# A change to a kernel

A Trainium2 kernel in Tile. Each change is traced through the code before it is run; then its result is given, and at the end why.

## The inputs

From the reference program:

~~~python
kernel_name = 'mk_macaron_d1_jaxref_r8_1e36f4'
~~~

The reference program's inputs, by name, type and shape:

~~~text
L0_attn_x: float32 [8, 512, 128]
L0_attn_Q: float32 [16, 64, 128]
L0_attn_K: float32 [16, 64, 128]
L0_attn_VO: float32 [16, 128, 128]
L0_ffn_qweights: int32 [6, 128, 128]
L0_ffn_scales: float32 [6, 128, 8]
L0_ffn_biases: float32 [6, 128]
L0_ffn_lora_a: float32 [6, 32, 128]
L0_ffn_lora_b: float32 [6, 128, 32]
L0_ffn_ln_gamma: float32 [3, 128]
L0_ffn_ln_beta: float32 [3, 128]
~~~

## The kernel

This version passes the check below.

~~~python
import math
from contextlib import ExitStack
import concourse.bass as bass
import concourse.tile as tile
from concourse import mybir
from concourse.bass import ts
from concourse.masks import make_identity
from concourse._compat import with_exitstack
F32 = mybir.dt.float32
I32 = mybir.dt.int32
AF = mybir.ActivationFunctionType
ALU = mybir.AluOpType
AX = mybir.AxisListType
@with_exitstack
def kernel_body(
    ctx: ExitStack,
    tc: tile.TileContext,
    x: bass.AP,
    wq: bass.AP,
    wk: bass.AP,
    vo: bass.AP,
    qweights: bass.AP,
    scales: bass.AP,
    biases: bass.AP,
    lora_a: bass.AP,
    lora_b: bass.AP,
    ln_gamma: bass.AP,
    ln_beta: bass.AP,
    out: bass.AP,
):
    nc = tc.nc
    B, T, D = x.shape
    H, R, _ = wq.shape
    NL = qweights.shape[0]
    NB = NL // 2
    NG = scales.shape[2]
    GROUP = D // NG
    LR = lora_a.shape[1]
    P = 128
    NC = T // P
    Q4 = P // 32
    EPS = 1e-5
    HP = H // 2
    SUP = 32.0
    assert 2 * R == P and H % 2 == 0
    assert D == P and T == NC * P == 512
    const = ctx.enter_context(tc.tile_pool(name="const", bufs=1))
    work = ctx.enter_context(tc.tile_pool(name="work", bufs=3))
    small = ctx.enter_context(tc.tile_pool(name="small", bufs=8))
    psum = ctx.enter_context(tc.tile_pool(name="psum", bufs=1, space=bass.MemoryType.PSUM))
    def bank(name, tag):
        return psum.tile([P, NC, P], F32, tag=tag, name=name, bufs=1)
    ident = const.tile([P, P], F32, name="ident")
    make_identity(nc, ident)
    mhalf = const.tile([P, NC], F32, name="mhalf")
    nc.gpsimd.memset(mhalf, -0.5)
    vecs = const.tile([P, D], F32, name="vecs")
    nc.gpsimd.memset(vecs, 0.0)
    dummy = const.tile([P, 4], F32, name="dummy")
    nc.gpsimd.memset(dummy, 0.0)
    xs = [const.tile([P, NC, D], F32, name=f"x{b}") for b in range(B)]
    def load_x(b):
        nc.sync.dma_start(out=xs[b], in_=x[b].rearrange("(p c) d -> p c d", c=NC))
    q_i = const.tile([P, NL, D], I32, name="q_i")
    qk_sb = work.tile([P, 2, HP, D], F32, tag="eT", name="qk_sb", bufs=2)
    q_sb, k_sb = qk_sb[:, 0, :, :], qk_sb[:, 1, :, :]
    sc = const.tile([P, NL, NG], F32, name="sc")
    la = const.tile([LR, NL, D], F32, name="la")
    lb = const.tile([P, NL, LR], F32, name="lb")
    bias_bc = const.tile([P, NB, D], F32, name="bias_bc")
    vo_sb = const.tile([P, H, D], F32, name="vo_sb")
    groups = [(0, 2), (2, NL)]
    def load_q(l0, l1):
        nc.scalar.dma_start(
            out=q_i[:, l0:l1, :], in_=qweights.rearrange("l o d -> o l d")[:, l0:l1, :]
        )
    load_x(0)
    nc.scalar.dma_start(out=sc, in_=scales.rearrange("l o g -> o l g"))
    load_q(*groups[0])
    nc.sync.dma_start(out=lb, in_=lora_b.rearrange("l o r -> o l r"))
    nc.sync.dma_start(out=la, in_=lora_a.rearrange("l r d -> r l d"))
    load_q(*groups[1])
    nc.sync.dma_start(out=vecs[0:NL, :], in_=biases)
    nc.sync.dma_start(out=vecs[NL : NL + NB, :], in_=ln_gamma)
    nc.sync.dma_start(out=vecs[NL + NB : NL + 2 * NB, :], in_=ln_beta)
    nc.sync.dma_start(out=q_sb, in_=wq.rearrange("(g two) r d -> (two r) g d", two=2))
    nc.sync.dma_start(out=k_sb, in_=wk.rearrange("(g two) r d -> (two r) g d", two=2))
    nc.scalar.dma_start(
        out=bias_bc,
        in_=biases.rearrange("(k two) d -> two k d", two=2)[0].partition_broadcast(P),
    )
    load_x(1)
    load_x(2)
    nc.sync.dma_start(out=vo_sb, in_=vo.rearrange("h d e -> d h e"))
    for b in range(3, B):
        load_x(b)
    tasks = []
    def at(t, fn, *args):
        tasks.append((t, len(tasks), fn, args))
    def run_tasks():
        for _, _, fn, args in sorted(tasks, key=lambda x: x[:2]):
            fn(*args)
        tasks.clear()
    block = nc.cur_bb.bb.instructions
    begin = len(block)
    def table(fn):
        nc.scalar.activation(dummy[:, 0:1], dummy[:, 1:2], fn)
    warm = {}
    def busy(n):
        for _ in range(n):
            nc.tensor.transpose(warm["p"], ident, ident)
    def idle_bank(tag):
        if tag == "scores":
            p = psum.tile([P, 2, T], F32, tag=tag, name=f"warm_{tag}", bufs=2)
            warm["p"] = p[:, 0, :P]
        else:
            warm["p"] = bank(f"warm_{tag}", tag)[:, 0, :]
    cols = const.tile([P, NL + 2 * NB], F32, name="cols")
    ncol = NL + 2 * NB
    beta_at = NL + NB
    def columns():
        pt = bank("pt_cols", "g1")
        nc.tensor.transpose(pt[:, 0, :ncol], vecs[:ncol, :], ident[:ncol, :ncol])
        nc.scalar.copy(cols, pt[:, 0, :ncol])
    w = const.tile([P, NL, NG, GROUP], F32, name="w")
    wf = w.rearrange("p l g k -> p l (g k)")
    lbT = const.tile([LR, NL, P], F32, name="lbT")
    wT = const.tile([P, NL, P], F32, name="wT")
    class Weights:
        def __init__(self, l0, l1):
            self.l0, self.l1, self.n = l0, l1, l1 - l0
        def dequantized(self):
            l = slice(self.l0, self.l1)
            nc.vector.tensor_scalar(wf[:, l, :], q_i[:, l, :], 1.0 / 7.5, -1.0, ALU.mult, ALU.add)
            nc.vector.tensor_tensor(
                w[:, l], w[:, l],
                sc[:, l, :].unsqueeze(3).to_broadcast([P, self.n, NG, GROUP]), ALU.mult,
            )
        def lora_turn(self):
            self.pt = pt = bank(f"pt_lb{self.l0}", "acc1")
            for l in range(self.n):
                nc.tensor.transpose(pt[:LR, l, :], lb[:, self.l0 + l, :], ident)
        def lora_keep(self):
            nc.vector.tensor_copy(lbT[:, self.l0 : self.l1, :], self.pt[:LR, : self.n, :])
        def lora(self):
            self.pl = bank(f"pl{self.l0}", "acc1")
            for l in range(self.n):
                nc.tensor.matmul(
                    self.pl[:, l, :], lhsT=lbT[:, self.l0 + l, :], rhs=la[:, self.l0 + l, :],
                    start=True, stop=True,
                )
        def add(self):
            l = slice(self.l0, self.l1)
            nc.vector.tensor_tensor(wf[:, l, :], wf[:, l, :], self.pl[:, : self.n, :], ALU.add)
        def turn(self):
            pt = bank(f"pt_w{self.l0}", "acc1")
            for l in range(self.n):
                nc.tensor.transpose(pt[:, l, :], wf[:, self.l0 + l, :], ident)
            nc.scalar.copy(wT[:, self.l0 : self.l1, :], pt[:, : self.n, :])
    qT_w = const.tile([P, HP, P], F32, name="qT_w")
    kT_w = const.tile([P, HP, P], F32, name="kT_w")
    def projection_weights(src, dst, g0, scale, nm, t, t_keep):
        def turn():
            pt = bank(f"pt_{nm}{g0}", "acc1")
            for j in range(NC):
                nc.tensor.transpose(pt[:, j, :], src[:, g0 + j, :], ident)
            at_keep.append(pt)
        at_keep = []
        at(t, turn)
        at(t_keep, lambda: nc.scalar.mul(dst[:, g0 : g0 + NC, :], at_keep[0], scale))
    def transposed(src, name, tag):
        n = src.shape[1]
        p = bank(name, tag)
        for c in range(n):
            nc.tensor.transpose(p[:, c, :], src[:, c, :], ident)
        return p[:, :n, :]
    class Norm:
        def __init__(self, src, name, tag):
            self.src, self.name, self.tag = src, name, tag
        def stats(self):
            n = self.n = self.src.shape[1]
            st = small.tile([P, NC, 6], F32, tag="st", name=f"st_{self.name}")
            self.mv = small.tile([P, NC, 2], F32, tag="mv", name=f"mv_{self.name}")
            for c in range(n):
                nc.vector.bn_stats(out=st[:, c, :], in_=self.src[:, c, :])
            for c in range(n):
                nc.vector.bn_aggr(out=self.mv[:, c, :], in_=st[:, c, :])
        def root(self):
            n = self.n
            self.rstd = rstd = small.tile([P, NC], F32, tag="rstd", name=f"rstd_{self.name}")
            nc.gpsimd.tensor_scalar(rstd[:, :n], self.mv[:, :n, 1], EPS, None, ALU.add)
            nc.gpsimd.tensor_tensor(rstd[:, :n], rstd[:, :n], mhalf[:, :n], ALU.pow)
        def scale(self):
            z = work.tile([P, NC, D], F32, tag="z", name=f"z_{self.name}")
            for c in range(self.n):
                nc.vector.tensor_scalar(
                    z[:, c, :], self.src[:, c, :], self.mv[:, c, 0:1],
                    self.rstd[:, c : c + 1],
                    ALU.subtract, ALU.mult,
                )
            self.z = z[:, : self.n, :]
        def turn(self):
            self.p = transposed(self.z, f"p_{self.name}", self.tag)
    hTs = {}
    class Block:
        def __init__(self, f, k, b, tag):
            self.k, self.b, self.tag, self.name = k, b, tag, f"{f}_{k}_{b}"
        def first(self):
            self.py = bank(f"py{self.name}", self.tag)
            for c in range(NC):
                nc.tensor.matmul(
                    self.py[:, c, :], lhsT=hTs[self.b][:, c, :], rhs=wT[:, 2 * self.k, :],
                    start=True, stop=True,
                )
        def biased(self):
            y = work.tile([P, NC, D], F32, tag="y", name=f"y{self.name}")
            nc.vector.tensor_tensor(
                y, self.py, bias_bc[:, self.k, :].unsqueeze(1).to_broadcast([P, NC, D]), ALU.add
            )
            self.norm = Norm(y, self.name, self.tag)
            self.norm.stats()
        def root(self):
            self.norm.root()
        def scale(self):
            self.norm.scale()
        def turn(self):
            self.norm.turn()
        def gelu(self):
            k = self.k
            self.aT = work.tile([P, NC, P], F32, tag="aT", name=f"aT{self.name}")
            nc.scalar.activation(
                self.aT, self.norm.p, AF.Gelu,
                bias=cols[:, beta_at + k : beta_at + k + 1],
                scale=cols[:, NL + k : NL + k + 1],
            )
        def second(self):
            self.po = bank(f"po{self.name}", self.tag)
            nc.tensor.matmul(
                self.po, lhsT=wT[:, 2 * self.k + 1, :], rhs=self.aT, start=True, stop=True
            )
        def add(self):
            i = 2 * self.k + 1
            nc.vector.scalar_tensor_tensor(
                hTs[self.b], self.po, cols[:, i : i + 1], hTs[self.b], ALU.add, ALU.add
            )
    def ffn_start(n, f, b):
        hTs[b] = work.tile([P, NC, P], F32, tag="hT", name=f"hT{f}_{b}", bufs=4)
        nc.scalar.copy(hTs[b], n.p)
    def ffn_add(f, b, tag):
        ph = transposed(hTs[b], f"ph{f}_{b}", tag)
        nc.vector.scalar_tensor_tensor(xs[b], ph, 0.5, xs[b], ALU.mult, ALU.add)
        if f == 1:
            store(b)
    class Part:
        def __init__(self, f, b, c0, c1, tag):
            self.b, self.c = b, slice(c0, c1)
            self.n, self.tag, self.name = c1 - c0, tag, f"{f}_{b}_{c0}"
        def norm(self, src, kind):
            self.nm = Norm(src, f"{kind}{self.name}", self.tag)
            self.nm.stats()
        def root(self):
            self.nm.root()
        def scale(self):
            self.nm.scale()
        def turn(self):
            self.nm.turn()
        def start(self):
            h = work.tile([P, NC, P], F32, tag="hT", name=f"hT{self.name}", bufs=4)
            self.hT = h[:, : self.n, :]
            nc.scalar.copy(self.hT, self.nm.p)
        def bias(self, k):
            h = psum.tile([P, 2, T], F32, tag="scores", name=f"py{k}_{self.name}", bufs=2)
            self.py = h[:, 0, : self.n * D].rearrange("p (c d) -> p c d", c=self.n)
            nc.tensor.matmul(
                self.py, lhsT=ident[:, 2 * k : 2 * k + 1].to_broadcast([P, P]),
                rhs=vecs.unsqueeze(1).to_broadcast([P, self.n, D]),
                start=True, stop=False,
            )
        def first(self, k):
            for c in range(self.n):
                nc.tensor.matmul(
                    self.py[:, c, :], lhsT=self.hT[:, c, :], rhs=wT[:, 2 * k, :],
                    start=False, stop=c == self.n - 1,
                )
        def block_norm(self, k):
            self.norm(self.py, f"b{k}_")
        def gelu(self, k):
            a = work.tile([P, NC, P], F32, tag="aT", name=f"aT{k}_{self.name}")
            self.aT = a[:, : self.n, :]
            nc.scalar.activation(
                self.aT, self.nm.p, AF.Gelu,
                bias=cols[:, beta_at + k : beta_at + k + 1],
                scale=cols[:, NL + k : NL + k + 1],
            )
        def second(self, k):
            self.po = bank(f"po{k}_{self.name}", self.tag)[:, : self.n, :]
            nc.tensor.matmul(
                self.po, lhsT=wT[:, 2 * k + 1, :], rhs=self.aT, start=True, stop=True
            )
        def add(self, k):
            i = 2 * k + 1
            nc.vector.scalar_tensor_tensor(
                self.hT, self.po, cols[:, i : i + 1], self.hT, ALU.add, ALU.add
            )
        def end(self):
            self.ph = transposed(self.hT, f"ph{self.name}", self.tag)
        def sum(self):
            x = xs[self.b][:, self.c, :]
            nc.vector.scalar_tensor_tensor(x, self.ph, 0.5, x, ALU.mult, ALU.add)
    def lay_parts(f, b, times, t_block, lag, idle, then):
        HB, LAG = 5.5, 2.55
        for i in range(2):
            m = Part(f, b, 2 * i, 2 * i + 2, f"g{i}")
            for t, fn in zip(times[i], (
                lambda m=m: (m.norm(xs[b][:, m.c, :], "n"), m.root()), m.scale, m.turn, m.start,
                lambda m=m: m.bias(0),
            )):
                at(t, fn)
            for k in range(NB):
                t = t_block + HB * k + (0, lag if k == 0 else LAG)[i]
                at(t, m.first, k)
                at(t + 0.6, m.block_norm, k)
                at(t + 1.3, m.root)
                at(t + 2.5, m.scale)
                at(t + 3.0, m.turn)
                at(t + 3.6, m.gelu, k)
                at(t + 4.25, m.second, k)
                if k + 1 < NB:
                    at(t + 4.3, m.bias, k + 1)
                at(t + 5.0, m.add, k)
                if i == 0:
                    for dt, n in ((0.6, 3), (2.0, 2), (3.4, idle[k]), (4.9, 2)):
                        at(t + dt, busy, n)
            t = t_block + HB * NB + LAG * i
            at(t, m.end)
            at(t + 0.4, m.sum)
            then(m, t)
    class Unit:
        def __init__(self, f, b):
            self.f, self.b, self.tag = f, b, f"g{f}"
            self.n = Norm(xs[b], f"n{f}_{b}", self.tag)
        def lay_start(self, times, tag=None):
            if tag:
                self.tag = self.n.tag = tag
            for at_n, (fn, *args) in zip(times, (
                (self.n.stats,), (self.n.root,), (self.n.scale,), (self.n.turn,),
                (ffn_start, self.n, self.f, self.b),
            )):
                at(at_n, fn, *args)
        def lay_block(self, k, t, i, first=None):
            m = Block(self.f, k, self.b, self.tag)
            u, d, r, z, p, g = first or (
                t + 24.5 + 0.8 * i, t + 25.4 + 1.5 * i, t + 27.0 + 1.5 * i, t + 29.5 + i,
                t + 31.3 + 0.4 * i, t + 31.9 + 0.05 * i,
            )
            at(u, m.first)
            at(d, m.biased)
            at(r, m.root)
            at(z, m.scale)
            at(p, m.turn)
            at(g, m.gelu)
            t += 0 if first else SUP
            at(t + 21.0 + 0.9 * i, m.second)
            at(t + 22.0 + 0.8 * i, m.add)
        def lay_end(self, t, i):
            at(t + 24.5 + 0.8 * i, ffn_add, self.f, self.b, self.tag)
    xTs, accs, part_of = {}, {}, {}
    def lay_attn_input(b, t):
        n = Norm(xs[b], f"an{b}", "g0")
        def keep():
            xTs[b] = work.tile([P, NC, P], F32, tag="xT", name=f"axT{b}", bufs=2)
            nc.scalar.copy(xTs[b], n.p)
        at(t - SUP + 29.9, n.stats)
        at(t - 0.5, n.root)
        at(t + 3.6, n.scale)
        at(t + 17.6, n.turn)
        at(t + 18.4, keep)
    T_SCORES = (0.2, 1.05, 5.35, 6.2, 10.5, 11.35, 15.65, 16.5)
    T_MAX = (1.15, 2.3, 6.3, 7.45, 11.45, 12.6, 16.6, 17.75)
    T_EXP = (2.4, 3.8, 7.6, 9.0, 12.7, 14.1, 17.9, 20.3)
    T_INV = (3.9, 5.3, 8.65, 10.3, 14.15, 15.4, 20.1, 21.8)
    T_POOL = (4.0, 5.4, 9.2, 10.4, 14.2, 15.5, 20.1, 21.8)
    T_ACT = (5.3, 5.9, 10.4, 11.0, 15.5, 16.1, 21.8, 22.4)
    T_TURN = (8.7, 10.4, 14.2, 15.5, 18.9, 20.2, 23.6, 28.4)
    class Pair:
        def __init__(self, n):
            self.n, self.b, self.g = n, n // HP, n % HP
            self.name = f"{self.b}_{self.g}"
            self.last = n == B * HP - 1
        def qk_tile(self):
            self.qk = work.tile([P, 2, T], F32, tag="qk", name=f"qk{self.name}", bufs=2)
        def project(self, i, tag):
            if i == 0:
                self.qk_tile()
            self.pg = bank(f"p{'qk'[i]}{self.name}", tag)
            nc.tensor.matmul(
                self.pg, lhsT=(qT_w, kT_w)[i][:, self.g, :], rhs=xTs[self.b],
                start=True, stop=True,
            )
            pg = self.pg
            return lambda: nc.scalar.copy(self.qk[:, i, :], pg.rearrange("p c q -> p (c q)"))
        def lay_project(self, i, tag, t, t_keep):
            done = []
            at(t, lambda: done.append(self.project(i, tag)))
            at(t_keep, lambda: done[0]())
        def project_both(self):
            self.qk_tile()
            self.pg = psum.tile([P, 2, T], F32, tag="scores", name=f"pqk{self.name}", bufs=2)
            for i in range(2):
                nc.tensor.matmul(
                    self.pg[:, i, :], lhsT=(qT_w, kT_w)[i][:, self.g, :], rhs=xTs[self.b],
                    start=True, stop=True,
                )
        def keep_both(self):
            nc.scalar.copy(self.qk, self.pg)
        def project_part(self, j, i, tag):
            pg = bank(f"p{'qk'[j]}{self.name}_{i}", tag)[:, :2, :]
            nc.tensor.matmul(
                pg, lhsT=(qT_w, kT_w)[j][:, self.g, :], rhs=xTs[self.b][:, 2 * i : 2 * i + 2, :],
                start=True, stop=True,
            )
            nc.scalar.copy(self.qk[:, j, ts(i, T // 2)], pg.rearrange("p c q -> p (c q)"))
        def v_tile(self):
            self.v = work.tile([P, NC, 2, D], F32, tag="v", name=f"v{self.name}", bufs=2)
        def value(self, p, c):
            nc.tensor.matmul(
                p, lhsT=xTs[self.b][:, c, :], rhs=vo_sb[:, 2 * self.g : 2 * self.g + 2, :],
                start=True, stop=True,
            )
        def values(self):
            self.v_tile()
            self.pv = psum.tile([P, NC, 2, D], F32, tag="scores", name=f"pv{self.name}", bufs=2)
            for c in range(NC):
                self.value(self.pv[:, c, :, :], c)
        def keep_values(self):
            nc.scalar.copy(self.v, self.pv)
        def lay_half_values(self, i, tag, t, t_keep):
            p = []
            def products():
                if i == 0:
                    self.v_tile()
                p.append(bank(f"pv{self.name}_{i}", tag))
                for c in range(2):
                    self.value(p[0][:, 2 * c : 2 * c + 2, :], 2 * i + c)
            at(t, products)
            at(t_keep, lambda: nc.scalar.copy(
                self.v[:, 2 * i : 2 * i + 2, :, :].rearrange("p c h d -> p (c h) d"), p[0]
            ))
        def scores(self, c):
            if c == 0:
                self.nm = small.tile([P, NC, 2], F32, tag="nm", name=f"nm{self.name}")
                self.den = small.tile([P, NC, 2], F32, tag="den", name=f"den{self.name}")
                self.rden = small.tile([P, NC, 2], F32, tag="rden", name=f"rden{self.name}")
                self.ps, self.e = {}, {}
            ps = psum.tile([P, 2, T], F32, tag="scores", name=f"ps{self.name}_{c}", bufs=2)
            for j in range(2):
                rows = slice(j * R, (j + 1) * R)
                nc.tensor.matmul(
                    ps[:, j, :], lhsT=self.qk[rows, 0, ts(c, P)], rhs=self.qk[rows, 1, :],
                    start=True, stop=True,
                )
            self.ps[c] = ps
        def maxima(self, c):
            nc.vector.tensor_reduce(self.nm[:, c, :], self.ps[c], AX.X, ALU.max, negate=True)
        def exps(self, c):
            e = work.tile([P, 2, T], F32, tag="e", name=f"e{self.name}_{c}", bufs=4)
            for j in range(2):
                nc.scalar.activation(
                    e[:, j, :], self.ps[c][:, j, :], AF.Exp,
                    bias=self.nm[:, c, j : j + 1], accum_out=self.den[:, c, j : j + 1],
                )
            self.e[c] = e
        def inverse(self, c):
            nc.vector.reciprocal(self.rden[:, c, :], self.den[:, c, :])
        def divide(self, c, j, engine):
            e, r = self.e[c][:, j, :], self.rden[:, c, j : j + 1]
            if engine == "pool":
                nc.gpsimd.tensor_scalar(e, e, r, None, ALU.mult)
            else:
                nc.scalar.activation(e, e, AF.Copy, scale=r)
        def turn(self, c):
            if c == 0:
                self.tr = work.tile(
                    [P, Q4, 2 * NC, NC, 32], F32, tag="tr", name=f"tr{self.name}", bufs=2
                )
            nc.vector.transpose(
                self.tr[:, :, :, c, :],
                self.e[c].rearrange("p h (k j r) -> p j (h k) r", j=Q4, r=32),
            )
        def exchange(self):
            self.eT = work.tile(
                [P, Q4, 2 * NC, P], F32, tag="eT", name=f"eT{self.name}", bufs=2
            )
            for s in range(Q4):
                for i in range(Q4):
                    j = (i + s) % Q4
                    queue = nc.scalar if self.last and i % 2 else nc.sync
                    queue.dma_start(
                        out=self.eT[32 * j : 32 * (j + 1), i, :, :].rearrange("p a q -> p (a q)"),
                        in_=self.tr[32 * i : 32 * (i + 1), j, :, :, :].rearrange(
                            "p a c r -> p (a c r)"
                        ),
                    )
        def attend(self, j, k, tiles):
            first = self.g == 0 and j == 0 and k == 0
            if first:
                accs[self.b] = [
                    psum.tile([P, T], F32, tag=f"acc{i}", name=f"acc{i}_{self.b}", bufs=1)
                    for i in range(2)
                ]
            end = self.g == HP - 1 and k == NC - 1
            for i in range(tiles):
                rows = slice(i * P // tiles, (i + 1) * P // tiles)
                nc.tensor.matmul(
                    accs[self.b][i], lhsT=self.v[rows, k, j, :],
                    rhs=self.eT[rows, :, j * NC + k, :], start=first,
                    stop=end and (j == 1 or i == 1)
                    or self.b == B - 1 and i == 1 and self.g == HP - 3 and j == 0 and k == NC - 1,
                )
    def by_chunks(p, n=NC):
        return p.rearrange("p (i c q) -> p i c q", i=Q4, q=32)
    def attn_add(b):
        oT = work.tile([P, NC, P], F32, tag="oT", name=f"oT{b}", bufs=2)
        a = work.tile([P, T], F32, tag="a", name=f"a{b}", bufs=1)
        nc.scalar.copy(a, accs[b][1])
        nc.vector.tensor_tensor(
            oT.rearrange("p c (i q) -> p i c q", q=32), by_chunks(accs[b][0]), by_chunks(a),
            ALU.add,
        )
        def turn():
            po = transposed(oT, f"pot{b}", "g1")
            nc.vector.tensor_tensor(xs[b], xs[b], po, ALU.add)
        return turn
    def lay_last_sum(b, t, times):
        for i in range(2):
            c = slice(2 * i, 2 * i + 2)
            oT = work.tile([P, NC, P], F32, tag="oT", name=f"oT{b}_{i}", bufs=2)[:, :2, :]
            p = []
            at(t, lambda i=i, c=c, oT=oT: (nc.scalar.copy if i else nc.vector.tensor_copy)(
                oT.rearrange("p c (i q) -> p i c q", q=32), by_chunks(accs[b][0])[:, :, c, :],
            ))
            at(t + times[i][0], lambda i=i, oT=oT, p=p: p.append(
                transposed(oT, f"pot{b}_{i}", f"g{i}")
            ))
            at(t + times[i][1], lambda c=c, p=p: nc.vector.tensor_tensor(
                xs[b][:, c, :], xs[b][:, c, :], p[0], ALU.add
            ))
    def lay_other_sum(b, t):
        a = work.tile([P, NC, P], F32, tag="oT", name=f"other{b}", bufs=2)
        at(t, lambda: nc.scalar.copy(
            a.rearrange("p c (i q) -> p i c q", q=32), by_chunks(accs[b][1])
        ))
        def add():
            p = transposed(a, f"pother{b}", "g0")
            nc.vector.tensor_tensor(xs[b], xs[b], p, ALU.add)
        at(t + 1.5, add)
    pairs = [Pair(n) for n in range(B * HP)]
    TURNS = B * HP // 2
    def lay_turn(s):
        t = s * SUP
        two = pairs[2 * s : 2 * s + 2]
        last = s == TURNS - 1
        for x in range(2 * NC):
            m, c = two[x // NC], x % NC
            early = last and x > NC + 1
            at(t + T_SCORES[x], m.scores, c)
            at(t + T_MAX[x], m.maxima, c)
            at(t + (T_EXP[x] if not early else 17.9 + 1.4 * (c - 2)), m.exps, c)
            at(t + (T_INV[x] if not early else 20.1 + 1.2 * (c - 2)), m.inverse, c)
            at(t + (T_POOL[x] if not early else 20.2 + 1.2 * (c - 2)), m.divide, c, 0, "pool")
            at(t + (T_ACT[x] if not early else 20.3 + 1.25 * (c - 2)), m.divide, c, 1, "act")
            at(t + (T_TURN[x] if not early else 21.5 + 1.3 * (c - 2)), m.turn, c)
        at(t + 16.4, two[0].exchange)
        at(t + (29.6 if not last else 22.9), two[1].exchange)
        if not last:
            late = 2.3 if s % (HP // 2) == HP // 2 - 1 else 0.0
            a, b = pairs[2 * s + 2], pairs[2 * s + 3]
            a.lay_project(0, "g0", t + 17.7 + late, t + 18.6 + late)
            a.lay_project(1, "g1", t + 18.5 + late, t + 19.5 + late * 0.7)
            at(t + 26.2, b.project_both)
            at(t + 27.9, b.keep_both)
        if s:
            at(t + (22.75 if not last else 22.0), two[0].values)
            at(t + (24.5 if not last else 23.7), two[0].keep_values)
        at(t + (27.95 if not last else 23.8), two[1].values)
        at(t + (29.7 if not last else 25.6), two[1].keep_values)
        if s:
            a, b = pairs[2 * s - 2], pairs[2 * s - 1]
            for m, j, u in ((a, 0, 1.9), (a, 1, 7.1), (b, 0, 12.2)):
                for k in range(NC):
                    at(t + u + 0.43 * k, m.attend, j, k, 2)
            early = s % (HP // 2) == 0 or last
            for k, u in enumerate((19.4, 19.8, 20.2, 20.6) if early else (19.4, 19.8, 30.0, 30.4)):
                at(t + u, b.attend, 1, k, 1)
        if s and s % (HP // 2) == 0:
            r = s // (HP // 2) - 1
            done = []
            at(t + 22.9, lambda: done.append(attn_add(r)))
            at(t + 25.3, lambda: done[0]())
    def store(b):
        nc.sync.dma_start(out=out[b].rearrange("(p c) d -> p c d", c=NC), in_=xs[b])
    T0 = -33.0
    at(T0 + 0.1, table, AF.Gelu)
    at(T0 + 1.4, idle_bank, "acc0")
    at(T0 + 1.5, busy, 18)
    at(T0 + 6.0, busy, 4)
    at(T0 + 9.65, columns)
    for (l0, l1), times in zip(groups, (
        (5.4, 5.5, 6.1, 6.55, 7.3, 7.8), (8.3, 9.0, 10.0, 11.4, 12.5, 12.65)
    )):
        m = Weights(l0, l1)
        for t, fn in zip(
            times, (m.dequantized, m.lora_turn, m.lora_keep, m.lora, m.add, m.turn)
        ):
            at(T0 + t, fn)
    for (t, t_keep), (src, dst, g0, scale, nm) in zip((
        (17.55, 18.0), (20.0, 20.4), (23.05, 23.4), (26.0, 26.1)
    ), (
        (q_sb, qT_w, 0, 1.0 / math.sqrt(D), "q"), (k_sb, kT_w, 0, 1.0, "k"),
        (q_sb, qT_w, NC, 1.0 / math.sqrt(D), "q"), (k_sb, kT_w, NC, 1.0, "k"),
    )):
        projection_weights(src, dst, g0, scale, nm, T0 + t, T0 + t_keep)
    def input_part(m, t):
        def keep():
            if m.c.start == 0:
                xTs[m.b] = work.tile([P, NC, P], F32, tag="xT", name=f"axT{m.b}", bufs=2)
            nc.scalar.copy(xTs[m.b][:, m.c, :], m.nm.p)
        at(t + 0.8, m.norm, xs[m.b][:, m.c, :], "an")
        at(t + 1.6, m.root)
        at(t + 2.9, m.scale)
        at(t + 3.6, m.turn)
        at(t + 4.1, keep)
    lay_parts(
        0, 0, [[T0 + t for t in times] for times in (
            (3.7, 6.4, 7.2, 7.6, 7.5), (4.3, 7.7, 8.2, 8.6, 9.6)
        )],
        T0 + 8.7, 2.55, (2, 2, 2), input_part,
    )
    at(T0 + 27.3, table, AF.Exp)
    for t in (26.6, 28.0, 29.9, 30.8):
        at(T0 + t, busy, 6)
    for t in (5.3, 10.4, 15.6, 16.4 + 15.5):
        at(t, busy, 8)
    pairs[0].qk_tile()
    for i in range(2):
        for j, tm, tag in zip((1, 0), ((-3.6, -3.5), (-1.1, 0.1))[i], ("acc1", f"g{i}")):
            at(tm, pairs[0].project_part, j, i, tag)
    pairs[1].lay_project(0, "g1", 2.4, 3.72)
    pairs[1].lay_project(1, "acc1", 3.2, 3.74)
    pairs[0].lay_half_values(0, "acc1", 9.5, 10.3)
    pairs[0].lay_half_values(1, "acc1", 13.0, 15.4)
    for s in range(TURNS):
        lay_turn(s)
    for b, times, first in (
        (1, (-3.3, -2.9, -1.6, 1.95, 3.7), (4.5, 4.9, 6.4, 8.6, 15.0, 17.65)),
        (2, (-1.5, -1.4, 3.5, 7.1, 8.9), (9.45, 11.1, 12.5, 15.6, 17.6, 17.66)),
    ):
        m = Unit(0, b)
        m.lay_start(times, f"g{b - 1}")
        m.lay_block(0, 0.0, b - 1, first)
        for k in (1, 2):
            m.lay_block(k, (k - 1) * SUP, b - 1)
        m.lay_end(2 * SUP, b - 1)
    Q = HP // 2
    for b in range(B):
        t = b * Q * SUP
        if b:
            lay_attn_input(b, t - SUP)
        if b > 2:
            u = t - 5 * SUP
            m = Unit(0, b)
            m.lay_start((u - 2.0, u - 1.9, u + 3.7, u + 17.65, u + 18.9))
            for k in range(NB):
                m.lay_block(k, u + k * SUP, 0)
            m.lay_end(u + 3 * SUP, 0)
        if b < B - 1:
            u = t + (Q + 1) * SUP
            m = Unit(1, b)
            m.lay_start((u - 2.1, u - 1.8, u + 4.7, u + 17.5, u + 18.8))
            for k in range(NB):
                m.lay_block(k, u + k * SUP, 1)
            m.lay_end(u + 3 * SUP, 1)
    t = TURNS * SUP
    a, b = pairs[-2:]
    for i in range(2 * NC):
        at(t + 10.0 + 0.43 * i, a.attend, i // NC, i % NC, 1)
        at(t + 26.0 + 0.43 * i, b.attend, i // NC, i % NC, 1)
    lay_other_sum(B - 1, t + 14.0)
    E = t + 30.0
    def store_part(m, t):
        at(t + 0.8, lambda: nc.sync.dma_start(
            out=out[m.b].rearrange("(p c) d -> p c d", c=NC)[:, m.c, :], in_=xs[m.b][:, m.c, :]
        ))
    at(t + 25.8, idle_bank, "scores")
    at(t + 25.9, busy, 12)
    lay_last_sum(B - 1, E, ((0.9, 1.4), (1.0, 2.4)))
    lay_parts(
        1, B - 1, [[E + t for t in times] for times in (
            (1.8, 3.7, 4.2, 4.6, 1.5), (2.8, 4.8, 5.3, 5.7, 1.6)
        )],
        E + 5.0, 1.4, (6, 6, 6), store_part,
    )
    at(E + 1.65, idle_bank, "acc1")
    at(E + 1.7, busy, 18)
    run_tasks()
    end = len(block)
    before = {}
    for i in list(block)[begin:end]:
        if i.engine in before:
            tc.add_manual_dep(
                i, before[i.engine],
                mybir.DependencyInfo(mybir.DependencyClass.NoSync, mybir.DependencyReason.DATA),
                reason="order of the tasks",
            )
        before[i.engine] = i.name
_INS = [
    "L0_attn_x",
    "L0_attn_Q",
    "L0_attn_K",
    "L0_attn_VO",
    "L0_ffn_qweights",
    "L0_ffn_scales",
    "L0_ffn_biases",
    "L0_ffn_lora_a",
    "L0_ffn_lora_b",
    "L0_ffn_ln_gamma",
    "L0_ffn_ln_beta",
]
def kernel(**inputs):
    import numpy as _np
    import concourse.bacc as _bacc
    import concourse.tile as _tile
    from concourse import mybir as _mybir
    from concourse.bass_utils import run_bass_kernel_spmd as _run
    nc = _bacc.Bacc("TRN2", target_bir_lowering=False, num_devices=1)
    arrays, args = {}, []
    for name in _INS:
        a = _np.ascontiguousarray(inputs[name])
        arrays[f"in_{name}_dram"] = a
        args.append(
            nc.dram_tensor(
                f"in_{name}_dram", a.shape, _mybir.dt.from_np(a.dtype), kind="ExternalInput"
            ).ap()
        )
    shape = inputs["L0_attn_x"].shape
    args.append(nc.dram_tensor("out_0_dram", shape, F32, kind="ExternalOutput").ap())
    with _tile.TileContext(nc) as tc:
        kernel_body(tc, *args)
    r = _run(nc, [arrays], core_ids=[0])
    return r.results[0]["out_0_dram"]
~~~

## The check

Each version is built for the chip and then run in the instruction-level simulator with its race detector on. The run must end, and the outputs must be finite and agree with the reference within bounds. A version can fail by a data race, a semaphore race, a deadlock, NaN or inf, wrong values, a read of memory that it has not written, or a refusal by the build. The simulator fills memory that was never written with NaN and refuses most reads of bytes that still belong to an earlier tile. Tile gives a tile its slot at its first write; tiles of one tag take their slots in the order in which the code first writes them, while other ready work may be reordered; a deadlock over slots is found when the kernel is built.

## Change 1, to the kernel above

~~~diff
--- before.py
+++ after.py
@@ -335,6 +335,7 @@
             at(t, m.end)
             at(t + 0.4, m.sum)
             then(m, t)
+    exp_again = set()
     class Unit:
         def __init__(self, f, b):
             self.f, self.b, self.tag = f, b, f"g{f}"
@@ -347,41 +348,46 @@
                 (ffn_start, self.n, self.f, self.b),
             )):
                 at(at_n, fn, *args)
-        def lay_block(self, k, t, i, first=None):
-            m = Block(self.f, k, self.b, self.tag)
-            u, d, r, z, p, g = first or (
-                t + 24.5 + 0.8 * i, t + 25.4 + 1.5 * i, t + 27.0 + 1.5 * i, t + 29.5 + i,
-                t + 31.3 + 0.4 * i, t + 31.9 + 0.05 * i,
-            )
-            at(u, m.first)
-            at(d, m.biased)
-            at(r, m.root)
-            at(z, m.scale)
-            at(p, m.turn)
-            at(g, m.gelu)
-            t += 0 if first else SUP
-            at(t + 21.0 + 0.9 * i, m.second)
-            at(t + 22.0 + 0.8 * i, m.add)
-        def lay_end(self, t, i):
-            at(t + 24.5 + 0.8 * i, ffn_add, self.f, self.b, self.tag)
+        def lay_blocks(self, s, i, first=None, kinds=range(4)):
+            for k in range(NB):
+                m = Block(self.f, k, self.b, self.tag)
+                u, d, r, z = first if first and k == 0 else (s * SUP + x for x in T_FIRST[kinds[s % 4]][i])
+                at(u, m.first)
+                at(d, m.biased)
+                at(r, m.root)
+                at(z, m.scale)
+                s += 1
+                t = s * SUP
+                at(t + 17.65 + 0.1 * i, m.turn)
+                at(t + 22.0 + 0.1 * i, m.gelu)
+                exp_again.add(t + 22.3)
+                at(t + 25.4 + 0.8 * i, m.second)
+                at(t + 26.3 + 0.8 * i, m.add)
+            at(t + T_END[i], ffn_add, self.f, self.b, self.tag)
     xTs, accs, part_of = {}, {}, {}
     def lay_attn_input(b, t):
         n = Norm(xs[b], f"an{b}", "g0")
         def keep():
             xTs[b] = work.tile([P, NC, P], F32, tag="xT", name=f"axT{b}", bufs=2)
             nc.scalar.copy(xTs[b], n.p)
-        at(t - SUP + 29.9, n.stats)
-        at(t - 0.5, n.root)
-        at(t + 3.6, n.scale)
-        at(t + 17.6, n.turn)
-        at(t + 18.4, keep)
+        at(t - SUP + 32.1, n.stats)
+        at(t + 1.0, n.root)
+        at(t + 4.7, n.scale)
+        at(t + 17.65, n.turn)
+        at(t + 17.8, keep)
     T_SCORES = (0.2, 1.05, 5.35, 6.2, 10.5, 11.35, 15.65, 16.5)
     T_MAX = (1.15, 2.3, 6.3, 7.45, 11.45, 12.6, 16.6, 17.75)
-    T_EXP = (2.4, 3.8, 7.6, 9.0, 12.7, 14.1, 17.9, 20.3)
-    T_INV = (3.9, 5.3, 8.65, 10.3, 14.15, 15.4, 20.1, 21.8)
-    T_POOL = (4.0, 5.4, 9.2, 10.4, 14.2, 15.5, 20.1, 21.8)
-    T_ACT = (5.3, 5.9, 10.4, 11.0, 15.5, 16.1, 21.8, 22.4)
-    T_TURN = (8.7, 10.4, 14.2, 15.5, 18.9, 20.2, 23.6, 28.4)
+    T_EXP = (2.4, 3.8, 7.6, 9.0, 12.7, 14.1, 17.9, 19.3)
+    T_INV = (3.9, 5.3, 8.65, 10.3, 14.15, 15.4, 20.1, 20.6)
+    T_POOL = (4.0, 5.4, 9.2, 10.4, 14.2, 15.5, 20.15, 20.65)
+    T_ACT = (5.3, 5.9, 10.4, 11.0, 15.5, 16.1, 20.7, 21.3)
+    T_TURN = (8.7, 10.4, 14.2, 15.5, 18.9, 20.5, 21.9, 23.2)
+    T_EARLY, T_LATE = (28.8, 29.7, 32.3, 35.6), (31.4, 32.0, 33.8, 36.0)
+    T_FIRST = (
+        (T_EARLY, None), (T_EARLY, (24.2, 25.0, 26.8, 35.5)), (None, T_EARLY),
+        ((25.5, 26.5, 28.5, 35.5), T_EARLY), (T_EARLY, T_LATE),
+    )
+    T_END = (31.4, 31.4)
     class Pair:
         def __init__(self, n):
             self.n, self.b, self.g = n, n // HP, n % HP
@@ -519,16 +525,17 @@
                 )
     def by_chunks(p, n=NC):
         return p.rearrange("p (i c q) -> p i c q", i=Q4, q=32)
-    def attn_add(b):
+    def attn_copy(b, a):
+        a.append(work.tile([P, T], F32, tag="a", name=f"a{b}", bufs=1))
+        nc.scalar.copy(a[0], accs[b][1])
+    def attn_add(b, a):
         oT = work.tile([P, NC, P], F32, tag="oT", name=f"oT{b}", bufs=2)
-        a = work.tile([P, T], F32, tag="a", name=f"a{b}", bufs=1)
-        nc.scalar.copy(a, accs[b][1])
         nc.vector.tensor_tensor(
-            oT.rearrange("p c (i q) -> p i c q", q=32), by_chunks(accs[b][0]), by_chunks(a),
+            oT.rearrange("p c (i q) -> p i c q", q=32), by_chunks(accs[b][0]), by_chunks(a[0]),
             ALU.add,
         )
         def turn():
-            po = transposed(oT, f"pot{b}", "g1")
+            po = transposed(oT, f"pot{b}", "acc1")
             nc.vector.tensor_tensor(xs[b], xs[b], po, ALU.add)
         return turn
     def lay_last_sum(b, t, times):
@@ -571,32 +578,30 @@
             at(t + (T_ACT[x] if not early else 20.3 + 1.25 * (c - 2)), m.divide, c, 1, "act")
             at(t + (T_TURN[x] if not early else 21.5 + 1.3 * (c - 2)), m.turn, c)
         at(t + 16.4, two[0].exchange)
-        at(t + (29.6 if not last else 22.9), two[1].exchange)
+        at(t + (24.5 if not last else 22.9), two[1].exchange)
         if not last:
-            late = 2.3 if s % (HP // 2) == HP // 2 - 1 else 0.0
             a, b = pairs[2 * s + 2], pairs[2 * s + 3]
-            a.lay_project(0, "g0", t + 17.7 + late, t + 18.6 + late)
-            a.lay_project(1, "g1", t + 18.5 + late, t + 19.5 + late * 0.7)
-            at(t + 26.2, b.project_both)
-            at(t + 27.9, b.keep_both)
+            for m, u in ((a, 21.9), (b, 27.0)):
+                at(t + u, m.project_both)
+                at(t + u + 1.7, m.keep_both)
         if s:
-            at(t + (22.75 if not last else 22.0), two[0].values)
-            at(t + (24.5 if not last else 23.7), two[0].keep_values)
-        at(t + (27.95 if not last else 23.8), two[1].values)
-        at(t + (29.7 if not last else 25.6), two[1].keep_values)
+            at(t + (23.6 if not last else 22.0), two[0].values)
+            at(t + (25.3 if not last else 23.7), two[0].keep_values)
+        at(t + (29.7 if not last else 23.8), two[1].values)
+        at(t + (31.4 if not last else 25.6), two[1].keep_values)
         if s:
             a, b = pairs[2 * s - 2], pairs[2 * s - 1]
             for m, j, u in ((a, 0, 1.9), (a, 1, 7.1), (b, 0, 12.2)):
                 for k in range(NC):
                     at(t + u + 0.43 * k, m.attend, j, k, 2)
-            early = s % (HP // 2) == 0 or last
-            for k, u in enumerate((19.4, 19.8, 20.2, 20.6) if early else (19.4, 19.8, 30.0, 30.4)):
-                at(t + u, b.attend, 1, k, 1)
+            for k in range(NC):
+                at(t + 18.5 + 0.43 * k, b.attend, 1, k, 1)
         if s and s % (HP // 2) == 0:
             r = s // (HP // 2) - 1
-            done = []
-            at(t + 22.9, lambda: done.append(attn_add(r)))
-            at(t + 25.3, lambda: done[0]())
+            done, a = [], []
+            at(t + 17.85, attn_copy, r, a)
+            at(t + 24.4, lambda: done.append(attn_add(r, a)))
+            at(t + 26.9, lambda: done[0]())
     def store(b):
         nc.sync.dma_start(out=out[b].rearrange("(p c) d -> p c d", c=NC), in_=xs[b])
     T0 = -33.0
@@ -652,34 +657,30 @@
     for s in range(TURNS):
         lay_turn(s)
     for b, times, first in (
-        (1, (-3.3, -2.9, -1.6, 1.95, 3.7), (4.5, 4.9, 6.4, 8.6, 15.0, 17.65)),
-        (2, (-1.5, -1.4, 3.5, 7.1, 8.9), (9.45, 11.1, 12.5, 15.6, 17.6, 17.66)),
+        (1, (-3.3, -2.9, -1.6, 1.95, 3.7), (4.5, 4.9, 6.4, 8.6)),
+        (2, (-1.5, -1.4, 3.5, 7.1, 8.9), (9.45, 11.1, 12.5, 15.6)),
     ):
         m = Unit(0, b)
         m.lay_start(times, f"g{b - 1}")
-        m.lay_block(0, 0.0, b - 1, first)
-        for k in (1, 2):
-            m.lay_block(k, (k - 1) * SUP, b - 1)
-        m.lay_end(2 * SUP, b - 1)
+        m.lay_blocks(-1, b - 1, first, (4,) * 4)
     Q = HP // 2
     for b in range(B):
-        t = b * Q * SUP
         if b:
-            lay_attn_input(b, t - SUP)
+            lay_attn_input(b, (b * Q - 1) * SUP)
         if b > 2:
-            u = t - 5 * SUP
+            s = (b - 1) * Q - 1
+            t = s * SUP
             m = Unit(0, b)
-            m.lay_start((u - 2.0, u - 1.9, u + 3.7, u + 17.65, u + 18.9))
-            for k in range(NB):
-                m.lay_block(k, u + k * SUP, 0)
-            m.lay_end(u + 3 * SUP, 0)
+            m.lay_start((t + 0.1, t + 1.1, t + 5.8, t + 24.0, t + 24.7))
+            m.lay_blocks(s, 0)
         if b < B - 1:
-            u = t + (Q + 1) * SUP
+            s = (b + 1) * Q + 1
+            t = s * SUP
             m = Unit(1, b)
-            m.lay_start((u - 2.1, u - 1.8, u + 4.7, u + 17.5, u + 18.8))
-            for k in range(NB):
-                m.lay_block(k, u + k * SUP, 1)
-            m.lay_end(u + 3 * SUP, 1)
+            m.lay_start((t + 0.1, t + 1.1, t + 4.7, t + 17.65, t + 17.85))
+            m.lay_blocks(s, 1)
+    for t in sorted(exp_again):
+        at(t, table, AF.Exp)
     t = TURNS * SUP
     a, b = pairs[-2:]
     for i in range(2 * NC):
~~~

### Trace

1. The diff, hunk by hunk.
- `exp_again = set()`: a new Python set of times.
- `lay_blocks` replaces `lay_block` and `lay_end`: new times for `first`, `biased`, `root`, `scale`, `turn`, `gelu`, `second`, `add`, and `ffn_add` at `t + T_END[i]`. It touches PSUM tags g0 and g1 and work tags y, z, aT and hT.
- `lay_attn_input`: times only (g0, xT).
- The `T_*` tables: softmax times moved. `T_FIRST` and `T_END` are new.
- `attn_copy` is split from `attn_add`; the `pot` bank moves from g1 to acc1.
- `lay_turn`: projections move from g0/g1 to `scores`; values, exchange and attends are retimed.
- Bottom: units call `lay_blocks`; loads of the Exp table are added.

2. Sizes. `projection_weights` fills `qT_w` at g0 = 0 and NC = 4, four columns each, so HP = 8 and Q = 4. The old code laid block 0 and then `for k in (1, 2)`, so NB = 3 and NL = 6. TURNS = 4B, with B at least 3 because of `load_x(2)`. PSUM is scores 2 x 2 banks plus g0, g1, acc0 and acc1, which makes 8. No tag is added.

3. Can `T_FIRST[...]` yield None? Unit(0, b>2) starts at s = 4(b-1)-1, so s%4 runs 3, 0, 1 with i = 0: `(25.5, ...)`, `T_EARLY`, `T_EARLY`. Unit(1, b) starts at s = 4b+5, so s%4 runs 1, 2, 3 with i = 1: `(24.2, ...)`, `T_EARLY`, `T_EARLY`. Units 1 and 2 of f = 0 use row 4, which is full. None is never unpacked.

4. Does `attn_copy` at 17.85 read acc1 too early? The attends at 18.5 pass `tiles` = 1, so `for i in range(tiles)` writes only `accs[b][0]`. The last write of `accs[b][1]` is at 12.2 + 3·0.43 = 13.49, with stop from `end and (j == 1 or i == 1)`. The copy comes after it. `attn_add` at 24.4 follows the last acc0 attend at 19.79. The closure's `a` is the list from `done, a = [], []`, the last binding of that name in `lay_turn`. The new `pot` in acc1 at 26.9 follows the copy, and the next `accs` write is at 1.9 of the next turn.

5. Scores ring (2 slots), a middle turn. ps of x = 6 is written at 15.65 and last read by the exp at 17.9; x = 7 at 16.5 and 19.3. Then `project_both` a is at 21.9 (keep 23.6), values at 23.6 (keep 25.3), `project_both` b at 27.0 (keep 28.7), values at 29.7 (keep 31.4). The next scores are at 32.2 and 33.05. Each write comes after the read that frees its slot. Turn 0 lacks the first values: b takes the slot of x = 7, freed at 19.3.

6. Work rings. qk of pair 2s+2 is written at 23.6, after the last scores at 11.35 of pair 2s. v of pair 2s+1 at 31.4 replaces that of pair 2s-1, read until 19.79. eT of `two[1]` at 24.5 replaces that of pair 2s-1, read until 19.79, and its last `turn` is at 23.2. e of x = 7 at 19.3 replaces that of x = 3, turned at 15.5. For z in turn 4b-1, at most three are live (scales at 3.5, 4.7 and 5.8) against bufs = 3. All of these hold.

7. Attention input. Unit(0, b) ends at turn 4b-2, offset 31.4; `n.stats` for b runs at turn 4b-1, offset 0.1, so it follows the addition to `xs[b]`. The `keep` at 17.8 precedes `project_both` at 21.9, which reads `xTs[b]`. On g0 in that turn the input's bank is freed at 17.8, and, for b from 2 to B-2, Unit(0, b+1) turns at 24.0.

8. One unit on its own bank, middle turn, i = 1: p at 17.75, gelu at 22.1, po at 26.2, add at 27.1, py at 28.8, biased at 29.7. Each bank is read before the next write. `ffn_add` at 31.4 comes after the add at 27.1, and in the main turns the next g1 user, Unit(1, b+1), comes a turn later at 17.65.

9. Where does the last Unit(1, ·) end? With b = B-2, s = 4(B-1)+1 = 4B-3. After three increments s = 4B = TURNS, so `ffn_add` is laid at TURNS·32 + 31.4. The tail has `E = t + 30.0` with t = TURNS·32, so this task is at E + 1.4. The removed `lay_end` put it at t + 24.5 + 0.8 = E - 4.7, before the tail's use of g1.

10. Who else uses g1 there? `lay_last_sum(B - 1, E, ((0.9, 1.4), (1.0, 2.4)))` for i = 1 runs `transposed(oT, f"pot{b}_{i}", f"g{i}")` at E + 1.0 and the DVE `tensor_tensor` that reads `p[0]` at E + 2.4. Sorted order on g1:
- E + 1.0: PE writes `pot_1` into g1.
- E + 1.4: `ffn_add` has PE write `ph` into g1, then DVE `scalar_tensor_tensor(xs[b], ph, ...)`.
- E + 2.4: DVE reads `pot_1`.
g1 has `bufs=1`.

11. Does that only stall? The PE transpose of `ph` needs the slot of `pot_1`, which is released only after the DVE read at E + 2.4. That read stands behind `ffn_add`'s `scalar_tensor_tensor` in DVE order, and the latter needs `ph`. Could the scheduler move the E + 2.4 read forward? The closing loop calls `tc.add_manual_dep(i, before[i.engine], ...)` for every instruction, chaining each engine in task order, so DVE may not reorder. Could `ph` take the slot first? Tiles of one tag are first written in code order, and PE is chained as well. The cycle is: `ph` transpose → release of `pot_1` → DVE add at E + 2.4 → DVE `scalar_tensor_tensor` → `ph` transpose. Nothing breaks it.

12. Is the tie at E + 1.4 relevant? The i = 0 add, also at about E + 1.4, uses g0, so either order leaves the cycle unchanged: 1.0 < 1.4 < 2.4 is what matters. A different B does not help either, since b = B-2 always ends at TURNS.

13. Remaining places. The `table(AF.Exp)` instructions write only `dummy` on ScalarE, in order after each gelu at 22.0 or 22.1. They follow the memset of `dummy` and use the same call as before. The Trainium skill's ScalarE page prices a switch of table set at about 2.7 µs, which costs time and not values. `attn_copy` is ScalarE from PSUM to SBUF, which that engine may do.

14. Weighing. No race or wrong-value suspicion survived; the moved reads close through their writers' times. The cycle in steps 10 and 11 is certain on every schedule, because both engine orders and the single g1 slot are fixed. It is a deadlock over slots, to be found when the kernel is built, before any simulated value exists. The forecast is a deadlock at the tail, between `ffn_add` of batch B-2 and `lay_last_sum`'s second half on g1.

Verdict before the run: it deadlocks (chance of passing: 4 in 100).

### Result

The version deadlocked.

~~~text
DeadlockException: Deadlock detected!
Tile ph1_6_8556 (needed by I-8557, InstMatmult from kernel.py::175) is waiting for a slot of tag 'g1' of pool 'psum' (bufs=1); all of that tag's slots are held by pot7_1_8553.
If the tiles on a line above must be live at the same time, raise bufs= for their tag or give some of them another tag.
  line 748, in kernel: with _tile.TileContext(nc) as tc:
~~~

## Trying a fix

Steps 9 to 11 found this fault: `ph1_6_8556`, needed by `I-8557`, is the `ffn_add` tile of batch B-2 = 6, and the holder `pot7_1_8553` is `lay_last_sum`'s second half. The second value of `T_END` must lie after `add` (27.1) and before E + 1.0 (31.0).

~~~diff
--- before.py
+++ after.py
@@ -388,5 +388,5 @@
         ((25.5, 26.5, 28.5, 35.5), T_EARLY), (T_EARLY, T_LATE),
     )
-    T_END = (31.4, 31.4)
+    T_END = (31.4, 28.0)
     class Pair:
         def __init__(self, n):
~~~

The final `ffn_add` now falls at E - 2.0, so `ph1_6` is written after the addition to `hT` and read before `pot7_1` asks for g1. Other i = 1 units also finish earlier, still after their `add` at 27.1, and the next g1 user comes a turn later. No tile or byte is added. The remaining risk is a second fault hidden by the build's stop; the rings recounted in the trace make that unlikely. Chance of passing: 88 in 100.

The patched version passed the check.

The run confirms that placing the i = 1 `ffn_add` at 28.0 cures the deadlock; nothing ran on a chip. It gives up the 31.4 place for every i = 1 unit, though only the last one stood in the cycle. "must lie after `add` (27.1) and before E + 1.0 (31.0)" is too strong: E + 1.0 is no limit, as a place between E + 2.4 and the tail's g1 turn at E + 5.3 also avoids this cycle. Retiming `lay_last_sum` is another place. "the next g1 user comes a turn later" does not fit `Unit(0, 2)`: it ends at turn 2, and the next user of g1 is `Unit(1, 0)` in turn 5, which leaves more room still.

## Why change 1 failed

The rule comes from the code: with one slot and each engine chained in task order by the closing `tc.add_manual_dep` loop, no other first write of the tag may fall between a tile's first write and its last read when the last read waits on that write, here because the write's own reader stands before that read on the same engine. Before the change, `lay_end` protected these lines, with the final `ffn_add` ahead of `lay_last_sum`'s use of g1.

On a chip. The build stops while the instructions are being ordered, so no program exists and nothing reaches a chip.

The trace in hindsight. The forecast was right, and by the true cause. Step 9 decided it by following the last `Unit(1, b)` to `s = 4B = TURNS`; steps 10 and 11 close the cycle with the g1 slot and the engine chains.

Step 6 is false in two numbers. It puts the last scores of pair 2s at 11.35, but that is `T_SCORES[5]`, which belongs to pair 2s+1; pair 2s ends with `T_SCORES[3]` = 6.2, so its conclusion that 23.6 comes later holds. It also says "scales at 3.5, 4.7 and 5.8". In turn 4b-1 the carried scale is that of a `Unit(1, ·)` block with s%4 = 2, whose `T_EARLY` entry is 35.6, so it falls at 3.6. The count of at most three holds.

Step 7's "Unit(0, b) ends at turn 4b-2" fails for b = 2: that unit starts at s = -1 and ends at turn 2, not 6, which is earlier still, so the conclusion holds.

The first result settled the slot cycle only. The patched version passed, so the check met no further fault behind it, which agrees with the conclusions of steps 4 to 8 and 13 without proving each one.

To carry over. When a task schedule is retimed and every engine is chained in task order, follow the last instance of each unit into the tail, and check that no other first write of its single-slot tag falls between a tile's first write and its last read if that last read waits on it, through data or through engine order.
